# A change to a kernel

A Trainium2 kernel in Tile. Each change is traced through the code before it is run; then its result is given, and at the end why.

## The inputs

From the reference program:

~~~python
kernel_name = 'mk_seq_postln_d1_jaxref_r8_93a8d7'
~~~

The reference program's inputs, by name, type and shape:

~~~text
L0_attn_hidden_states: float32 [2, 512, 512]
L0_attn_Wq: float32 [512, 4096]
L0_attn_bq: float32 [4096]
L0_attn_Wk: float32 [512, 1024]
L0_attn_bk: float32 [1024]
L0_attn_Wv: float32 [512, 1024]
L0_attn_bv: float32 [1024]
L0_attn_Wo: float32 [4096, 512]
L0_attn_bo: float32 [512]
L0_ffn_W_base: float32 [512, 512]
L0_ffn_b_base: float32 [512]
L0_ffn_lora_A: float32 [16, 8, 512]
L0_ffn_lora_B: float32 [16, 512, 8]
L0_ffn_router_W: float32 [16, 512]
L0_ffn_router_b: float32 [16]
L0_ffn_domain_prior: float32 [16]
L0_ffn_active: int32 [4]
~~~

## The kernel

This version passes the check below.

~~~python
from contextlib import ExitStack
import concourse.bass as bass
import concourse.tile as tile
from concourse import mybir
from concourse.bass import ds, ts
from concourse.masks import make_identity
from concourse._compat import with_exitstack
F32 = mybir.dt.float32
I32 = mybir.dt.int32
AF = mybir.ActivationFunctionType
ALU = mybir.AluOpType
AX = mybir.AxisListType
P = 128
H = 32
G = 8
R = H // G
D = 128
HALF = D // 2
THETA = 10000.0
MASKED = -3.0e38
LN_EPS = 1e-5
PRIOR_EPS = 1e-12
SCALING = 2.0
@with_exitstack
def postln_layer_kernel(
    ctx: ExitStack,
    tc: tile.TileContext,
    x: bass.AP,
    Wq: bass.AP,
    bq: bass.AP,
    Wk: bass.AP,
    bk: bass.AP,
    Wv: bass.AP,
    bv: bass.AP,
    Wo: bass.AP,
    bo: bass.AP,
    W_base: bass.AP,
    b_base: bass.AP,
    lora_A: bass.AP,
    lora_B: bass.AP,
    router_W: bass.AP,
    router_b: bass.AP,
    domain_prior: bass.AP,
    active: bass.AP,
    rope: bass.AP,
    out: bass.AP,
):
    nc = tc.nc
    B, S, HID = x.shape
    NT = B * S // P
    TPB = S // P
    KC = HID // P
    E_TOT, RK, _ = lora_A.shape
    O = W_base.shape[0]
    OC = O // P
    EA = active.shape[0]
    EAR = EA * RK
    NU = G * B
    BJ = O // P
    BLK = 32
    QB = P // BLK
    UNIT = S // BLK
    VG = 2
    VN = VG * D
    SCALE = 1.0 / float(D) ** 0.5
    MIXED = NU - 2 * B
    units = [divmod(u, B) for u in range(MIXED)] + [(g, b) for b in range(B) for g in range(G - 2, G)]
    sets = list(range(G - 2)) + [g for b in range(B) for g in range(G - 2, G)]
    NSETS = len(sets)
    def unit(u):
        return units[u]
    def set_of(u):
        return u // B if u < MIXED else MIXED // B + u - MIXED
    def set_units(n):
        return [u for u in range(NU) if set_of(u) == n]
    xf = x.flatten_outer_dims()
    outf = out.flatten_outer_dims()
    const = ctx.enter_context(tc.tile_pool(name="const", bufs=1))
    wow = ctx.enter_context(tc.tile_pool(name="wow", bufs=2))
    work = ctx.enter_context(tc.tile_pool(name="work", bufs=2))
    small = ctx.enter_context(tc.tile_pool(name="small", bufs=8))
    ps_q = ctx.enter_context(tc.tile_pool(name="ps_q", bufs=1, space=bass.MemoryType.PSUM))
    ps_k = ctx.enter_context(tc.tile_pool(name="ps_k", bufs=1, space=bass.MemoryType.PSUM))
    ps_sc = ctx.enter_context(tc.tile_pool(name="ps_sc", bufs=2, space=bass.MemoryType.PSUM))
    ps_ctx = ctx.enter_context(tc.tile_pool(name="ps_ctx", bufs=1, space=bass.MemoryType.PSUM))
    ps_wo = ctx.enter_context(tc.tile_pool(name="ps_wo", bufs=1, space=bass.MemoryType.PSUM))
    dram = ctx.enter_context(tc.tile_pool(name="dram", bufs=2, space=bass.MemoryType.DRAM))
    x_sb = const.tile([P, NT, HID], F32, name="x_sb")
    rope_sb = const.tile([P, 2, S], F32, name="rope_sb")
    bqkT = const.tile([P, H + G], F32, name="bqkT")
    arT = const.tile([P, KC, EAR + EA], F32, name="arT")
    bmT = const.tile([EAR + 1, O], F32, name="bmT")
    lp_bc = const.tile([P, EA], F32, name="lp_bc")
    ident = const.tile([P, P], F32, name="ident")
    maskw = const.tile([P, S], F32, name="maskw")
    eps_sb = const.tile([P, 1], F32, name="eps_sb")
    zt = [const.tile([P, QB, TPB - 1 + par, QB, BLK], F32, name=f"zt_{par}") for par in range(2)]
    proj_stack = ExitStack()
    proj = proj_stack.enter_context(tc.tile_pool(name="proj", bufs=1))
    wts = proj_stack.enter_context(tc.tile_pool(name="wts", bufs=2))
    xT = proj.tile([P, KC, B * S], F32, name="xT")
    xs = proj.tile([P, B, 4, KC // 2, S // 2], F32, name="xs")
    setup_stack = ExitStack()
    setup = setup_stack.enter_context(tc.tile_pool(name="setup", bufs=1))
    wqk = {}
    wos = {}
    wvs = {}
    def load_k(g):
        wk_g = wts.tile([P, KC, D], F32, tag="wk_g", name=f"wk_{g}")
        nc.sync.dma_start(out=wk_g, in_=Wk[:, ts(g, D)].rearrange("(c p) n -> p c n", p=P))
        wqk["k", g] = wk_g
    def load_q(n, k):
        wq_g = wts.tile([P, KC, 2 * D], F32, tag="wq_g", name=f"wq_{n}_{k}", bufs=3)
        lo = (sets[n] * R + 2 * k) * D
        nc.sync.dma_start(out=wq_g, in_=Wq[:, lo : lo + 2 * D].rearrange("(c p) n -> p c n", p=P))
        wqk["q", n, k] = wq_g
    def load_wo(n):
        wo_g = wow.tile([P, R, HID], F32, tag="wo_g", name=f"wo_{n}")
        nc.sync.dma_start(out=wo_g, in_=Wo[ts(sets[n], R * D), :].rearrange("(r p) n -> p r n", p=P))
        wos[n] = wo_g
    def load_wv(gg):
        wv_g = wts.tile([P, KC, VN], F32, tag="wv_g", name=f"wv_{gg}", bufs=1)
        nc.sync.dma_start(out=wv_g, in_=Wv[:, ts(gg, VN)].rearrange("(c p) n -> p c n", p=P))
        bv_g = wts.tile([P, VN], F32, tag="bv_g", name=f"bv_{gg}")
        nc.sync.dma_start(out=bv_g, in_=bv[ts(gg, VN)].partition_broadcast(P))
        wvs[gg] = wv_g, bv_g
    def load_x(t, n):
        nc.sync.dma_start(
            out=x_sb[:, t : t + n, :], in_=xf[t * P : (t + n) * P, :].rearrange("(t p) n -> p t n", p=P))
    make_identity(nc, ident)
    nc.gpsimd.memset(maskw, 0.0)
    tri = setup.tile([P, QB, BLK], F32, name="tri")
    nc.gpsimd.memset(tri, 0.0)
    nc.gpsimd.affine_select(
        out=tri, in_=tri, pattern=[[-BLK, QB], [-1, BLK]], compare_op=ALU.is_ge,
        fill=MASKED, base=0, channel_multiplier=1,
    )
    for r in range(QB):
        nc.gpsimd.tensor_copy(maskw[ts(r, BLK), S - BLK :], tri[ts(r, BLK), r, :])
    nc.gpsimd.memset(eps_sb, LN_EPS)
    for z in zt:
        nc.gpsimd.memset(z, 0.0)
    bqk = setup.tile([H + G, D], F32, name="bqk")
    nc.scalar.dma_start(out=bqk[:H, :], in_=bq.rearrange("(h d) -> h d", d=D))
    nc.scalar.dma_start(out=bqk[H:, :], in_=bk.rearrange("(h d) -> h d", d=D))
    for t in range(TPB):
        load_x(t, 1)
    load_k(0)
    load_q(0, 0)
    nc.sync.dma_start(out=rope_sb, in_=rope[:, 2:4, :])
    load_q(0, 1)
    load_wv(0)
    load_x(TPB, 2)
    load_x(TPB + 2, 2)
    load_k(1)
    bo_bc = setup.tile([P, HID], F32, name="bo_bc")
    nc.sync.dma_start(out=bo_bc, in_=bo.partition_broadcast(P))
    nc.sync.dma_start(out=bmT[EAR : EAR + 1, :], in_=b_base.rearrange("(a n) -> a n", a=1))
    load_q(1, 0)
    load_wo(0)
    act_e = setup.tile([EA, 1], I32, name="act_e")
    act_er = setup.tile([EAR, 1], I32, name="act_er")
    act_p = setup.tile([P, EA], I32, name="act_p")
    act2 = active.rearrange("(a o) -> a o", o=1)
    nc.gpsimd.dma_start(out=act_e, in_=act2)
    for a in range(EA):
        nc.gpsimd.dma_start(out=act_er[ts(a, RK), :], in_=active[a : a + 1].partition_broadcast(RK))
    nc.gpsimd.dma_start(out=act_p, in_=active.partition_broadcast(P))
    lane = setup.tile([P, 1], I32, name="lane")
    nc.gpsimd.iota(lane, pattern=[[0, 1]], base=0, channel_multiplier=1)
    a_act = setup.tile([EAR, HID], F32, name="a_act")
    r_act = setup.tile([EA, HID], F32, name="r_act")
    rb_act = setup.tile([EA, 1], F32, name="rb_act")
    pr_act = setup.tile([EA, 1], F32, name="pr_act")
    b_act = setup.tile([P, EA, BJ * RK], F32, name="b_act")
    def gather_experts():
        def non_negative(idx, n, m, name):
            lift = setup.tile([n, m], I32, name=f"lift_{name}")
            nc.vector.tensor_scalar(lift, idx, 0.0, float(E_TOT), ALU.is_lt, ALU.mult)
            full = setup.tile([n, m], I32, name=f"full_{name}")
            nc.vector.tensor_tensor(full, idx, lift, ALU.add)
            return full
        full_e = non_negative(act_e, EA, 1, "e")
        full_er = non_negative(act_er, EAR, 1, "er")
        full_p = non_negative(act_p, P, EA, "p")
        rank = setup.tile([EAR, 1], I32, name="rank")
        nc.vector.tensor_single_scalar(rank, lane[:EAR, :], RK - 1, op=ALU.bitwise_and)
        idx_a = setup.tile([EAR, 1], I32, name="idx_a")
        row_a = setup.tile([EAR, 1], I32, name="row_a")
        nc.vector.tensor_scalar(row_a, full_er, float(RK), None, ALU.mult)
        nc.vector.tensor_tensor(idx_a, row_a, rank, ALU.add)
        row_b = setup.tile([P, EA], I32, name="row_b")
        nc.vector.tensor_scalar(row_b, full_p, float(P), None, ALU.mult)
        idx_b = setup.tile([P, EA], I32, name="idx_b")
        nc.vector.tensor_tensor(idx_b, row_b, lane.to_broadcast([P, EA]), ALU.add)
        def gather(dst, src, idx):
            nc.gpsimd.indirect_dma_start(
                out=dst, out_offset=None, in_=src,
                in_offset=bass.IndirectOffsetOnAxis(ap=idx, axis=0),
            )
        gather(a_act, lora_A.rearrange("e r n -> (e r) n"), idx_a)
        gather(r_act, router_W, full_e)
        gather(rb_act, router_b.rearrange("(e o) -> e o", o=1), full_e)
        gather(pr_act, domain_prior.rearrange("(e o) -> e o", o=1), full_e)
        for a in range(EA):
            gather(b_act[:, a, :], lora_B.rearrange("e (p j) r -> (e p) (j r)", j=BJ), idx_b[:, a : a + 1])
    def transpose_token_tile(dst, src, pool, tag, copy):
        tp = pool.tile([P, KC, P], F32, tag=tag, name="tp")
        for c in range(KC):
            nc.tensor.transpose(tp[:, c, :], src[:, ts(c, P)], ident)
        copy(dst, tp)
    b_jar = setup.tile([P, BJ, EA, RK], F32, name="b_jar")
    def lora_weights(step):
        if step == 0:
            ta = ps_wo.tile([P, KC, EAR], F32, tag="wx", name="ta")
            for c in range(KC):
                nc.tensor.transpose(ta[:, c, :], a_act[:, ts(c, P)], ident[:EAR, :EAR])
            nc.vector.tensor_copy(arT[:, :, :EAR], ta)
            nc.vector.tensor_copy(b_jar, b_act.rearrange("p a (j r) -> p j a r", r=RK))
        elif step == 1:
            tr = ps_wo.tile([P, KC, EA], F32, tag="wx", name="tr")
            for c in range(KC):
                nc.tensor.transpose(tr[:, c, :], r_act[:, ts(c, P)], ident[:EA, :EA])
            nc.vector.tensor_copy(arT[:, :, EAR:], tr)
        else:
            tbm = ps_wo.tile([EAR, BJ, P], F32, tag="wx", name="tbm")
            for j in range(BJ):
                nc.tensor.transpose(tbm[:, j, :], b_jar[:, j, :, :].rearrange("p a r -> p (a r)"), ident)
            nc.vector.tensor_copy(bmT[:EAR, :].rearrange("k (p j) -> k j p", j=BJ), tbm)
    pr = {}
    def prior_weights(step):
        if step == 0:
            pr_eps = setup.tile([EA, 1], F32, name="pr_eps")
            nc.vector.tensor_scalar(pr_eps, pr_act, PRIOR_EPS, None, ALU.add)
            pr["lp"] = setup.tile([EA, 1], F32, name="lp")
            nc.scalar.activation(pr["lp"], pr_eps, AF.Ln)
        elif step == 1:
            lpb = setup.tile([EA, 1], F32, name="lpb")
            nc.vector.tensor_tensor(lpb, pr["lp"], rb_act, ALU.add)
            ones = setup.tile([EA, P], F32, name="ones")
            nc.vector.memset(ones, 1.0)
            pr["rep"] = setup.tile([EA, P], F32, name="lp_rep")
            nc.vector.tensor_scalar(pr["rep"], ones, lpb, None, ALU.mult)
        else:
            pl = ps_wo.tile([P, EA], F32, tag="wx", name="pl")
            nc.tensor.matmul(pl, lhsT=pr["rep"], rhs=ident[:EA, :EA], start=True, stop=True)
            nc.vector.tensor_copy(lp_bc, pl)
    kT = {}
    qT = {}
    v_sb = {}
    ropes = {}
    psq = {}
    sc = {}
    nmax = {}
    ptile = {}
    rden = {}
    db = {}
    pT = {}
    psc = {}
    ctxT = {}
    pwo = {}
    parts = [(u, i) for u in range(NU) for i in ((2, 3, 0, 1) if u == NU - 1 else range(TPB))]
    def v_mm(gg, t, c, pool, tag):
        if c == 0:
            psq["v", gg, t] = pool.tile([P, VN], F32, tag=tag, name="pv")
        nc.tensor.matmul(
            psq["v", gg, t], lhsT=xT[:, c, ts(t, P)], rhs=wvs[gg][0][:, c, :], start=(c == 0), stop=(c == KC - 1))
    def v_out(gg, t):
        v_sb[gg, t] = work.tile([P, VN], F32, tag="v", name=f"v_{gg}_{t}", bufs=11)
        nc.vector.tensor_tensor(v_sb[gg, t], psq["v", gg, t], wvs[gg][1], ALU.add)
    in_psum = set()
    def proj_mm(key, pool, tag, wt, cols, b, c):
        if c == 0:
            psq[key] = pool.tile([P, S], F32, tag=tag, name="pp")
            in_psum.add(key)
        nc.tensor.matmul(
            psq[key], lhsT=wt[:, c, cols], rhs=xT[:, c, ts(b, S)], start=(c == 0), stop=(c == KC - 1))
    def rope_step(key, bias_col, part, dst):
        q = psq[key]
        lo, hi = slice(0, HALF), slice(HALF, P)
        b_ap = bqkT[:, bias_col : bias_col + 1]
        if part == 0:
            ropes[key] = proj.tile([P, S], F32, tag="t2", name="t2", bufs=2)
        t2 = ropes[key]
        if part == 0:
            nc.vector.scalar_tensor_tensor(
                t2[lo, :], q[hi, :], b_ap[hi, :], rope_sb[hi, 1, :], ALU.add, ALU.mult)
        elif part == 1:
            nc.vector.scalar_tensor_tensor(
                t2[hi, :], q[lo, :], b_ap[lo, :], rope_sb[lo, 1, :], ALU.add, ALU.mult)
        else:
            t1 = proj.tile([P, S], F32, tag="raw0", name="t1", bufs=2) if key in in_psum else q
            nc.vector.scalar_tensor_tensor(t1, q, b_ap, rope_sb[:, 0, :], ALU.add, ALU.mult)
            nc.gpsimd.tensor_tensor(
                dst, t1[:].rearrange("p (n s) -> p n s", s=BLK), t2[:].rearrange("p (n s) -> p n s", s=BLK), ALU.add)
    def k_mm(u, c):
        g, b = unit(u)
        proj_mm(("k", u), ps_k, "k", wqk["k", g], slice(0, D), b, c)
    def k_rope(u, part):
        if part == 0:
            kT[u] = work.tile([P, UNIT, BLK], F32, tag="kT", name=f"kT_{u}")
        rope_step(("k", u), H + unit(u)[0], part, kT[u])
    def q_mm(u, r, c, pool, tag):
        g, b = unit(u)
        proj_mm(("q", u, r), pool, tag, wqk["q", set_of(u), r // 2], ts(r % 2, D), b, c)
    CH = KC // 2
    TH = S // 2
    ws = {}
    halves = {}
    def x_sums(b, step):
        b11, b12, b21, b22 = (
            xT[:, CH * k : CH * (k + 1), b * S + a * TH : b * S + (a + 1) * TH] for k in range(2) for a in range(2))
        t1, t2, t3, t4 = (xs[:, b, k] for k in range(4))
        nc.vector.tensor_tensor(
            *((t1, b12, b11), (t2, b22, t1), (t3, b22, b12), (t4, b21, t2))[step], ALU.subtract)
    def w_block(n, k, head, c_half):
        return wqk["q", n, k][:, CH * c_half : CH * (c_half + 1), ts(head, D)]
    def strassen_sums(engine, a11, a12, a21, a22, s1, s2, s4):
        engine.tensor_tensor(s1, a21, a22, ALU.add)
        engine.tensor_tensor(s2, s1, a11, ALU.subtract)
        engine.tensor_tensor(s4, a12, s2, ALU.subtract)
        engine.tensor_tensor(a21, a11, a21, ALU.subtract)
    def w_sums(n, k):
        w = ws[n, k] = proj.tile([P, 3, CH, D], F32, tag=f"ws{k}", name=f"ws_{n}_{k}")
        strassen_sums(
            nc.gpsimd, *(w_block(n, k, h, c) for h in range(2) for c in range(2)), *(w[:, m] for m in range(3)))
    def product(ps, wt, xt, start):
        for c in range(CH):
            nc.tensor.matmul(
                ps, lhsT=wt[:, c, :], rhs=xt[:, c, :], start=start and c == 0, stop=c == CH - 1,
                skip_group_check=True)
    def q_products(u, k, step):
        n, b = set_of(u), unit(u)[1]
        key = u, k
        w = ws[n, k]
        x1, x2 = (xT[:, CH * c : CH * (c + 1), ts(b, S)] for c in range(2))
        if step == 1:
            halves[key] = {"qx": ps_q.tile([P, TH], F32, tag="qx", name="qx")}
            product(halves[key]["qx"], w_block(n, k, 0, 0), x1[:, :, :TH], True)
        elif step == 2:
            halves[key]["qy"] = ps_q.tile([P, TH], F32, tag="qy", name="qy")
            product(halves[key]["qy"], w_block(n, k, 0, 1), x2[:, :, :TH], True)
        elif step == 6:
            product(halves[key]["qx"], w[:, 1], xs[:, b, 1], False)
        elif step == 5:
            product(halves[key]["qy"], w[:, 0], xs[:, b, 0], True)
        elif step == 7:
            product(halves[key]["qx"], w_block(n, k, 1, 0), xs[:, b, 2], False)
        elif step == 4:
            product(halves[key]["qx"], w_block(n, k, 1, 1), xs[:, b, 3], False)
        else:
            product(halves[key]["qy"], w[:, 2], x2[:, :, TH:], False)
    def q_copy(u, k, name):
        if name == "c21":
            nc.scalar.copy(psq["q", u, 2 * k + 1][:, :TH], halves[u, k]["qx"])
            return
        part = halves[u, k][name] = proj.tile([P, TH], F32, tag=name, name=name)
        nc.scalar.copy(part, halves[u, k]["qx"])
    def q_sum(u, k, step):
        key = u, k
        z = halves[key]
        if step == 0:
            psq["q", u, 2 * k] = proj.tile([P, S], F32, tag="raw0", name="q0", bufs=2)
            nc.vector.tensor_tensor(psq["q", u, 2 * k][:, :TH], z["qy"], z["p1"], ALU.add)
        elif step == 2:
            psq["q", u, 2 * k + 1] = proj.tile([P, S], F32, tag="raw1", name="q1")
            nc.vector.tensor_tensor(psq["q", u, 2 * k + 1][:, TH:], z["qy"], z["u3"], ALU.add)
        else:
            nc.vector.tensor_tensor(psq["q", u, 2 * k][:, TH:], z["qy"], z["u2"], ALU.add)
    def q_rope(u, r, part):
        if u not in qT:
            qT[u] = work.tile([P, UNIT, R, BLK], F32, tag="qT", name=f"qT_{u}")
        rope_step(("q", u, r), unit(u)[0] * R + r, part, qT[u][:, :, r, :])
    def width(s):
        p, n = divmod(s, QB)
        return p, n, (parts[p][1] * QB + n + 1) * BLK
    def score(s):
        p, n, w = width(s)
        u, i = parts[p]
        sc[s] = ps_sc.tile([P, S], F32, tag="sc", name="sc")
        nc.tensor.matmul(
            sc[s][:, :w], lhsT=qT[u][:, i * QB + n].rearrange("p r s -> p (r s)"),
            rhs=kT[u][:].rearrange("p n s -> p (n s)")[:, :w], start=True, stop=True)
    def masked_max(s):
        w = width(s)[2]
        nmax[s] = small.tile([P, 1], F32, tag="nmax", name="nmax")
        nc.vector.tensor_tensor_reduce(
            sc[s][:, :w], sc[s][:, :w], maskw[:, S - w :], -SCALE, -MASKED, ALU.add, ALU.min, nmax[s])
    def exponentials(s):
        w = width(s)[2]
        ptile[s] = work.tile([P, S], F32, tag="p", name=f"p_{s}", bufs=4)
        rden[s] = small.tile([P, 1], F32, tag="den", name="den")
        nc.scalar.activation(
            ptile[s][:, :w], sc[s][:, :w], AF.Exp, bias=nmax[s], scale=-1.0, accum_out=rden[s])
    def reciprocals(s):
        nc.vector.reciprocal(rden[s], rden[s])
    def normalise(s):
        w = width(s)[2]
        nc.scalar.activation(ptile[s][:, :w], ptile[s][:, :w], AF.Copy, scale=rden[s])
    def blocks_transposed(s):
        p, n, w = width(s)
        i = parts[p][1]
        z, last = zt[i % 2], TPB - 2 + i % 2
        if i:
            nc.vector.transpose(
                z[:, :, last - i : last, n, :].rearrange("p q j s -> p j q s"), ptile[s][:, : i * P])
        nc.vector.transpose(z[:, : n + 1, last, n, :], ptile[s][:, i * P : w])
    def blocks_out(p):
        i = parts[p][1]
        z, last = zt[i % 2], TPB - 2 + i % 2
        db[p] = dram.tile([QB, BLK, R, (i + 1) * P], F32, tag=f"db{i}", name=f"db_{p}")
        for r in range(R):
            nc.sync.dma_start(
                out=db[p][:, :, r, :].rearrange("q t x -> t q x"),
                in_=z[ts(r, BLK), :, last - i : last + 1].rearrange("t q j n s -> t q (j n s)"))
    def blocks_in(p):
        i = parts[p][1]
        pT[p] = work.tile([P, R, (TPB - 1 + i % 2) * P], F32, tag=f"pT{i % 2}", name=f"pT_{p}", bufs=1)
        nc.sync.dma_start(out=pT[p][:, :, : (i + 1) * P], in_=db[p][:].rearrange("q t r x -> (q t) r x"))
    def weigh(p, j):
        u, i = parts[p]
        g, b = unit(u)
        if j == 0:
            psc[p] = ps_ctx.tile([P, R, P], F32, tag="ctx", name="pc")
        nc.tensor.matmul(
            psc[p], lhsT=v_sb[g // VG, b * TPB + j][:, ts(g % VG, D)], rhs=pT[p][:, :, ts(j, P)],
            start=(j == 0), stop=(j == i))
    def context_out(p):
        ctxT[p] = work.tile([P, R, P], F32, tag="ctxT", name=f"ctxT_{p}", bufs=3)
        nc.scalar.copy(ctxT[p], psc[p])
    NHALF = HID // 2
    wt = {}
    cs = {}
    pw = {}
    def wo_block(n, c_half, n_half):
        return wos[n][:, CH * c_half : CH * (c_half + 1), ts(n_half, NHALF)]
    def wo_sums(n, step):
        if step == 0:
            wt[n] = wow.tile([P, 3, CH, NHALF], F32, tag="wt", name=f"wt_{n}", bufs=1)
        t1, t2, t4 = (wt[n][:, m] for m in range(3))
        b11, b12, b21, b22 = (wo_block(n, c_half, n_half) for c_half in range(2) for n_half in range(2))
        nc.vector.tensor_tensor(
            *((t1, b12, b11), (t2, b22, t1), (b12, b22, b12), (t4, b21, t2))[step], ALU.subtract)
    def ctx_block(k, head, c_half):
        return ctxT[2 * k + head][:, CH * c_half : CH * (c_half + 1), :]
    def ctx_sums(k):
        c = cs[k] = work.tile([P, 3, CH, P], F32, tag="cs", name=f"cs_{k}", bufs=1)
        strassen_sums(
            nc.gpsimd, *(ctx_block(k, h, c_half) for h in range(2) for c_half in range(2)), *(c[:, n] for n in range(3)))
    def wo_products(k, step):
        n = set_of(parts[2 * k][0])
        if step == 0:
            pw[k, "x"] = ps_wo.tile([P, NHALF], F32, tag="wx", name="wx")
            product(pw[k, "x"], ctx_block(k, 0, 0), wo_block(n, 0, 0), True)
        elif step == 1:
            pw[k, "y"] = ps_wo.tile([P, NHALF], F32, tag="wy", name="wy")
            product(pw[k, "y"], ctx_block(k, 0, 1), wo_block(n, 1, 0), True)
        elif step == 2:
            product(pw[k, "x"], cs[k][:, 1], wt[n][:, 1], False)
        elif step == 3:
            product(pw[k, "y"], cs[k][:, 0], wt[n][:, 0], True)
        elif step == 4:
            product(pw[k, "x"], ctx_block(k, 1, 0), wo_block(n, 0, 1), False)
        elif step == 6:
            product(pw[k, "x"], ctx_block(k, 1, 1), wt[n][:, 2], False)
        elif step == 7:
            product(pw[k, "y"], cs[k][:, 2], wo_block(n, 1, 1), False)
    def wo_add(k, bank, head, n_half):
        u, i = parts[2 * k + head]
        into = x_sb[:, unit(u)[1] * TPB + i, ts(n_half, NHALF)]
        nc.vector.tensor_tensor(into, pw[k, bank], into, ALU.add)
    def wo_adds(k, step):
        for bank, head, n_half in {
            1: (("x", 0, 0),), 2: (("y", 0, 0),), 3: (("x", 0, 1),), 4: (("y", 1, 1),),
            5: (("x", 1, 1),), 7: (("x", 1, 0),), 8: (("y", 0, 1),),
        }.get(step, ()):
            wo_add(k, bank, head, n_half)
    def wo_mm(p, r):
        u, i = parts[p]
        if r == 0:
            pwo[p] = ps_wo.tile([P, HID], F32, tag=("wx", "wy")[p % 2], name="po")
        nc.tensor.matmul(
            pwo[p], lhsT=ctxT[p][:, r, :], rhs=wos[set_of(u)][:, r, :], start=(r == 0), stop=(r == R - 1))
    def wo_out(p):
        u, i = parts[p]
        t = unit(u)[1] * TPB + i
        nc.vector.tensor_tensor(x_sb[:, t, :], pwo[p], x_sb[:, t, :], ALU.add)
    class Norm:
        def __init__(self, pool, n, name):
            self.mv = pool.tile([P, n, 2], F32, name=f"mv_{name}")
            self.rstd = pool.tile([P, n], F32, name=f"rstd_{name}")
            self.pool = pool
        def stats(self, i, src):
            st = self.pool.tile([P, 6], F32, tag="st", name="st", bufs=2)
            nc.vector.bn_stats(st, src)
            nc.vector.bn_aggr(self.mv[:, i, :], st)
        def root(self, lo, hi):
            nc.scalar.activation(self.rstd[:, lo:hi], self.mv[:, lo:hi, 1], AF.Sqrt, bias=eps_sb)
            nc.vector.reciprocal(self.rstd[:, lo:hi], self.rstd[:, lo:hi])
        def apply(self, i, dst, src=None):
            nc.vector.tensor_scalar(
                dst, dst if src is None else src, self.mv[:, i, 0:1], self.rstd[:, i : i + 1], ALU.subtract, ALU.mult)
    class Ffn:
        def __init__(self, name, tiles, pool, small_bank):
            self.name, self.pool, self.n = name, pool, len(tiles)
            self.small_bank = small_bank
            self.where = tiles
            self.tiles = [x_sb[:, t, :] for t in tiles]
            self.norm1 = Norm(pool, self.n, f"a{name}")
            self.norm2 = Norm(pool, self.n, f"f{name}")
            self.xT, self.py, self.y = {}, {}, {}
        def own(self, shape, name):
            return self.pool.tile(shape, F32, name=f"{name}_{self.name}")
        def centre(self, i):
            self.norm1.apply(i, self.tiles[i])
        def transpose(self, i, pool, tag):
            self.xT[i] = self.pool.tile([P, KC, P], F32, tag=f"x1T{self.where[i] % TPB}", name=f"x1T_{self.where[i]}")
            transpose_token_tile(self.xT[i], self.tiles[i], pool, tag, nc.scalar.copy)
        def route(self, i):
            if i == 0:
                self.zl = self.small_bank[0].tile([P, self.n, EAR + EA], F32, tag=self.small_bank[1], name="zl")
            for c in range(KC):
                nc.tensor.matmul(
                    self.zl[:, i, :], lhsT=self.xT[i][:, c, :], rhs=arT[:, c, :],
                    start=(c == 0), stop=(c == KC - 1))
        def logits(self):
            n = self.n
            self.lg = self.own([P, n, EA], "lg")
            lp_all = lp_bc.unsqueeze(1).to_broadcast([P, n, EA])
            nc.vector.tensor_tensor(self.lg, self.zl[:, :, EAR:], lp_all, ALU.add)
            nmx = self.own([P, n], "nmx")
            nc.vector.tensor_reduce(nmx, self.lg, AX.X, ALU.max, negate=True)
            nc.vector.tensor_tensor(
                self.lg, self.lg, nmx.unsqueeze(2).to_broadcast([P, n, EA]), ALU.add)
        def alphas(self):
            n = self.n
            al = self.own([P, n, EA], "al")
            nc.scalar.activation(al, self.lg, AF.Exp)
            sm = self.own([P, n], "sm")
            nc.vector.tensor_reduce(sm, al, AX.X, ALU.add)
            nc.vector.reciprocal(sm, sm)
            nc.vector.tensor_scalar(sm, sm, SCALING, None, ALU.mult)
            nc.vector.tensor_tensor(al, al, sm.unsqueeze(2).to_broadcast([P, n, EA]), ALU.mult)
            self.zs = self.own([P, n, EA, RK], "zs")
            for i in range(n):
                nc.vector.tensor_tensor(
                    self.zs[:, i],
                    self.zl[:, i, :EAR].rearrange("p (a r) -> p a r", r=RK),
                    al[:, i, :].unsqueeze(2).to_broadcast([P, EA, RK]),
                    ALU.mult,
                )
        def ones(self):
            self.zT = self.own([EAR + 1, self.n, P], "zT")
            nc.gpsimd.memset(self.zT[EAR:, :, :], 1.0)
        def low_rank(self):
            tz = self.small_bank[0].tile([EAR, self.n, P], F32, tag=self.small_bank[1], name="tz")
            for i in range(self.n):
                nc.tensor.transpose(tz[:, i, :], self.zs[:, i].rearrange("p a r -> p (a r)"), ident)
            nc.vector.tensor_copy(self.zT[:EAR], tz)
        def base(self, i, c, pool, tag):
            if c == 0:
                self.py[i] = pool.tile([P, O], F32, tag=tag, name="py")
            nc.tensor.matmul(
                self.py[i], lhsT=self.xT[i][:, c, :], rhs=wbT[:, c, :], start=(c == 0), stop=False)
        def finish(self, i):
            nc.tensor.matmul(self.py[i], lhsT=self.zT[:, i, :], rhs=bmT, start=False, stop=True)
            t = self.where[i]
            self.y[i] = self.pool.tile([P, O], F32, tag=f"y{t % TPB}", name=f"y_{t}")
            nc.vector.tensor_tensor(self.y[i], self.py[i], self.tiles[i], ALU.add)
            self.norm2.stats(i, self.y[i])
        def residual(self, i):
            nc.tensor.matmul(self.py[i], lhsT=ident, rhs=self.tiles[i], start=False, stop=False)
        def finish_in_bank(self, i):
            t = self.where[i]
            self.y[i] = self.pool.tile([P, O], F32, tag=f"y{t % TPB}", name=f"y_{t}")
            nc.tensor.matmul(self.py[i], lhsT=self.zT[:, i, :], rhs=bmT, start=False, stop=True)
            self.norm2.stats(i, self.py[i])
        def store(self, i, src=None):
            self.norm2.apply(i, self.y[i], src)
            nc.sync.dma_start(out=outf[ts(self.where[i], P), :], in_=self.y[i])
    NP = len(parts)
    T_END = QB * NP
    T_BEGIN = -8
    LAG_CTX = 12
    LAG_WO = 21
    LAST = QB * TPB * (NU - 2)
    extra = {}
    def put(slot, f):
        extra.setdefault(slot, []).append(f)
    copies = (nc.vector.tensor_copy, nc.scalar.copy)
    def v_tile(gg, t, pool, tag):
        for c in range(KC):
            v_mm(gg, t, c, pool, tag)
    put(T_BEGIN, gather_experts)
    for n, gg, t in [(2 * t - 1, 0, TPB + t) for t in range(TPB)] + [(2 * t + 11, 1, t) for t in range(3)]:
        put(n, lambda gg=gg, t=t: v_tile(gg, t, ps_wo, "wx"))
        put(n + 1, lambda gg=gg, t=t: v_out(gg, t))
    for n in range(TPB):
        put(n, lambda n=n: x_sums(0, n))
        put(n + 12, lambda n=n: x_sums(1, n))
    for k in range(3):
        put(-4 + k, lambda k=k: prior_weights(k))
        put(12 + 2 * k, lambda k=k: lora_weights(k))
    put(1, lambda: load_q(1, 1))
    put(6, lambda: load_wv(1))
    put(9, lambda: load_wo(1))
    for t in range(NT):
        put(2 + t, lambda t=t: nc.gpsimd.tensor_tensor(x_sb[:, t, :], x_sb[:, t, :], bo_bc, ALU.add))
    def q_from(u, k):
        return UNIT * u - 25 + 8 * k
    pairs = [(n, k) for n in range(NSETS) for k in range(R // 2)]
    for m, (n, k) in enumerate(pairs):
        if n:
            put(q_from(set_units(n)[0], k) - 9, lambda n=n, k=k: w_sums(n, k))
        if m > 3:
            before, k_before = pairs[m - 3]
            put(q_from(set_units(before)[-1], k_before) + 8, lambda n=n, k=k: load_q(n, k))
    for g in range(2, G):
        put(2 * UNIT * (g - 1) - 24, lambda g=g: load_k(g))
    for gg in range(2, G // VG):
        put(4 * UNIT * (gg - 1) + 30, lambda gg=gg: load_wv(gg))
    def wo_from(u):
        return UNIT * u + LAG_WO
    for n in range(2, NSETS):
        put(wo_from(set_units(n - 2)[-1] + 1) + 1, lambda n=n: load_wo(n))
    for n in range(NSETS - 2):
        for k in range(4):
            put(wo_from(set_units(n)[0]) - 1 + k, lambda n=n, k=k: wo_sums(n, k))
    plain_at = {}
    free = LAST + LAG_WO + 1
    for p in range(NP - 2 * TPB, NP):
        free = max(free, QB * p + LAG_CTX + parts[p][1] + 2)
        for step in range(2):
            plain_at[free + step] = p, step
        free += 2
    def slot(T):
        uq, step = divmod(T + 24, UNIT)
        kq, step = divmod(step, 8)
        now = B <= uq < NU
        if now and step != 7 and step != 4:
            q_products(uq, kq, {0: 2, 1: 6, 2: 5, 3: 7, 5: 4, 6: 3}[step])
        un, kn = (uq, 1) if kq == 0 else (uq + 1, 0)
        if B <= un < NU and step == 7:
            q_products(un, kn, 1)
        plain_q = T - T_BEGIN < UNIT and divmod(T - T_BEGIN, QB)
        if plain_q:
            r, c = plain_q
            q_mm(1, r, c, *q_banks[r])
        uk, l = divmod(T + UNIT, UNIT)
        if 0 < uk < NU and l < KC:
            k_mm(uk, l)
        gv, tv = divmod(2 * (uk - 3) + (l >= 11), NT)
        gv += 1
        new_v = 0 < gv < G // VG and (gv > 1 or tv >= 3)
        if new_v and l in (7, 8, 11, 12):
            for c in range(2):
                v_mm(gv, tv, 2 * (l in (8, 12)) + c, ps_k, "k")
        kw, sw = divmod(T - LAG_WO, 8)
        products = 0 <= kw < LAST // 8
        if products:
            wo_products(kw, sw)
        plain = plain_at.get(T)
        if plain:
            p, step_o = plain
            wo_mm(p, 2 * step_o)
            wo_mm(p, 2 * step_o + 1)
        if 0 <= T < T_END:
            score(T)
        pc, j = divmod(T - LAG_CTX, QB)
        if 0 <= pc < NP and j <= parts[pc][1]:
            weigh(pc, j)
        if now and step in (0, 2, 4, 6):
            q_copy(uq, kq, ("p1", "u2", "u3", "c21")[step // 2])
        pc, j = divmod(T - 1 - LAG_CTX, QB)
        if 0 <= pc < NP and j == parts[pc][1]:
            context_out(pc)
        if 0 <= T - 3 < T_END:
            normalise(T - 3)
        if 0 <= T - 1 < T_END:
            masked_max(T - 1)
            exponentials(T - 1)
        if products:
            wo_adds(kw, sw)
        if sw == 0 and 0 < kw <= LAST // 8:
            wo_adds(kw - 1, 8)
        if now and step in (1, 5, 7):
            q_sum(uq, kq, {1: 0, 5: 2, 7: 3}[step])
        if 0 <= T - 2 < T_END:
            reciprocals(T - 2)
        if 0 <= T - 4 < T_END:
            blocks_transposed(T - 4)
            if (T - 4) % QB == QB - 1:
                blocks_out((T - 4) // QB)
        if T % QB == 1 and 0 <= T // QB - 2 < NP:
            blocks_in(T // QB - 2)
        if 0 <= (T - LAG_WO + 1) // 8 < LAST // 8 and (T - LAG_WO + 1) % 8 == 0:
            ctx_sums((T - LAG_WO + 1) // 8)
        ur, sr = divmod(T + 24 - 7, UNIT)
        kr, sr = divmod(sr, 8)
        if B <= ur < NU and sr < 6:
            q_rope(ur, 2 * kr + (sr < 3), sr % 3)
        r, part = divmod(T - T_BEGIN - QB, QB)
        if 0 <= r < R and part < 3:
            q_rope(1, r, part)
        if 0 < uk < NU and l in (KC, KC + 1, KC + 2):
            k_rope(uk, l - KC)
        if new_v and l in (10, 14):
            v_out(gv, tv)
        if plain and step_o:
            wo_out(p)
        for f in extra.pop(T, ()):
            f()
    ctx.enter_context(tc.manual_schedule())
    spare = ((ps_wo, "wx"), (ps_wo, "wy"), (ps_ctx, "ctx"), (ps_sc, "sc"))
    q_banks = ((ps_q, "qx"), (ps_q, "qy"), (ps_q, "qx"), (ps_wo, "wy"))
    for t in range(TPB):
        transpose_token_tile(xT[:, :, ts(t, P)], x_sb[:, t, :], *spare[t], copies[t % 2])
    tb = ps_sc.tile([P, H + G], F32, tag="sc", name="tb")
    nc.tensor.transpose(tb, bqk, ident[: H + G, : H + G])
    nc.vector.tensor_copy(bqkT, tb)
    for c in range(KC):
        k_mm(0, c)
    for part in range(3):
        k_rope(0, part)
    for r in range(R):
        for c in range(KC):
            q_mm(0, r, c, *q_banks[r])
        for part in range(3):
            q_rope(0, r, part)
        if r:
            v_tile(0, r - 1, ps_wo, "wx")
            v_out(0, r - 1)
    v_tile(0, R - 1, ps_wo, "wx")
    v_out(0, R - 1)
    for t in range(TPB, NT):
        transpose_token_tile(xT[:, :, ts(t, P)], x_sb[:, t, :], *spare[t % 2 + 2], nc.scalar.copy)
    T_SETUP = 20
    for T in range(T_BEGIN, T_SETUP):
        slot(T)
    setup_stack.close()
    T_PROJ = T_END - 19
    for T in range(T_SETUP, T_PROJ):
        slot(T)
    proj_stack.close()
    ffn_pool = ctx.enter_context(tc.tile_pool(name="ffn", bufs=1))
    wb_sb = ffn_pool.tile([P, OC, HID], F32, name="wb_sb")
    nc.sync.dma_start(out=wb_sb, in_=W_base.rearrange("(c p) n -> p c n", p=P))
    wbT = ffn_pool.tile([P, KC, O], F32, name="wbT")
    order = [i for u, i in parts if u == NU - 1]
    K_BANK, WX, WY = (ps_k, "k"), (ps_wo, "wx"), (ps_wo, "wy")
    QX, QY, SC = (ps_q, "qx"), (ps_q, "qy"), (ps_sc, "sc")
    f0 = [Ffn(f"0{n}", [2 * n, 2 * n + 1], ffn_pool, K_BANK) for n in range(2)]
    fa = Ffn("1a", [TPB + i for i in order[:2]], ffn_pool, K_BANK)
    fb = Ffn("1b", [TPB + order[2]], ffn_pool, WX)
    fc = Ffn("1c", [TPB + order[3]], ffn_pool, WY)
    for f in (*f0, fa, fb, fc):
        f.ones()
    E = T_END
    A = LAST + LAG_WO
    for c in range(OC):
        put(T_PROJ + 5 + c, lambda c=c: transpose_token_tile(wbT[:, :, ts(c, P)], wb_sb[:, c, :], ps_k, "k", nc.scalar.copy))
    put(A + 1, lambda: [f.norm1.root(0, 2) for f in f0])
    for n, f in enumerate(f0):
        for k in range(2):
            put(A + (-7, -6, 0, 0)[2 * n + k], lambda f=f, k=k: f.norm1.stats(k, f.tiles[k]))
            put(A + 1 + n, lambda f=f, k=k: f.centre(k))
            put(A + 3 + n, lambda f=f, k=k: f.transpose(k, *(QX, QY)[k]))
    for n, f in enumerate(f0):
        at = A + 5 + n * 8
        for k in range(2):
            put(at, lambda f=f, k=k: f.route(k))
        put(at, f.logits)
        put(at + 1, f.alphas)
        for k in range(2):
            for c in range(KC):
                put(at + 1 + 2 * k + c // 2, lambda f=f, k=k, c=c: f.base(k, c, *(QX, QY)[k]))
        put(at + 3, f.low_rank)
        for k in range(2):
            put(at + 5, lambda f=f, k=k: f.finish(k))
        put(at + 6, lambda f=f: f.norm2.root(0, 2))
        for k in range(2):
            put(at + 6, lambda f=f, k=k: f.store(k))
    put(E + 8, lambda: fa.norm1.root(0, 2))
    for k in range(2):
        put((E + 2, E + 7)[k], lambda k=k: fa.norm1.stats(k, fa.tiles[k]))
        put(E + 8, lambda k=k: fa.centre(k))
        put(E + 10, lambda k=k: fa.transpose(k, *SC))
        put(E + 11, lambda k=k: fa.route(k))
    put(E + 11, fa.logits)
    put(E + 12, fa.alphas)
    put(E + 9, lambda: (fb.norm1.stats(0, fb.tiles[0]), fb.norm1.root(0, 1), fb.centre(0)))
    put(E + 11, lambda: fb.transpose(0, *QX))
    for T in range(T_PROJ, E + 13):
        slot(T)
    for c in range(KC):
        fa.base(0, c, *SC)
    fc.norm1.stats(0, fc.tiles[0])
    fc.norm1.root(0, 1)
    fc.centre(0)
    fb.route(0)
    fb.logits()
    fb.alphas()
    fa.low_rank()
    for c in range(KC):
        fa.base(1, c, *SC)
    fc.transpose(0, *QY)
    fb.low_rank()
    fa.finish(0)
    fa.finish(1)
    fc.route(0)
    fc.logits()
    fc.alphas()
    fa.norm2.root(0, 2)
    fa.store(0)
    fa.store(1)
    for c in range(KC):
        fb.base(0, c, *QX)
    fb.finish(0)
    fc.low_rank()
    for c in range(KC):
        fc.base(0, c, *QY)
    fc.residual(0)
    fb.norm2.root(0, 1)
    fb.store(0)
    fc.finish_in_bank(0)
    fc.norm2.root(0, 1)
    fc.store(0, fc.py[0])
_INS = [
    'L0_attn_hidden_states', 'L0_attn_Wq', 'L0_attn_bq', 'L0_attn_Wk', 'L0_attn_bk', 'L0_attn_Wv',
    'L0_attn_bv', 'L0_attn_Wo', 'L0_attn_bo', 'L0_ffn_W_base', 'L0_ffn_b_base', 'L0_ffn_lora_A',
    'L0_ffn_lora_B', 'L0_ffn_router_W', 'L0_ffn_router_b', 'L0_ffn_domain_prior', 'L0_ffn_active',
]
_OUTS = [((2, 512, 512), 'float32')]
def _rope_tables(S):
    import numpy as np
    half = np.arange(HALF, dtype=np.float32) / np.float32(HALF)
    inv_freq = np.float32(1.0) / np.float32(THETA) ** half
    ang = (np.arange(S, dtype=np.float32)[None, :] * inv_freq[:, None]).astype(np.float32)
    cos = np.cos(ang.astype(np.float64))
    sin = np.sin(ang.astype(np.float64))
    c = np.concatenate([cos, cos])
    s = np.concatenate([sin, -sin])
    q = 1.0 / np.sqrt(D)
    return np.ascontiguousarray(np.stack([c * q, s * q, c, s], axis=1).astype(np.float32))
def kernel(**inputs):
    import numpy as _np
    import concourse.bacc as _bacc
    import concourse.tile as _tile
    from concourse import mybir as _mybir
    from concourse.bass_utils import run_bass_kernel_spmd as _run
    nc = _bacc.Bacc("TRN2", target_bir_lowering=False, num_devices=1)
    arrays, args = {}, []
    given = [(name, _np.ascontiguousarray(inputs[name])) for name in _INS]
    given.append(("rope_tables", _rope_tables(_OUTS[0][0][1])))
    for name, a in given:
        arrays[f"in_{name}_dram"] = a
        args.append(nc.dram_tensor(f"in_{name}_dram", a.shape, _mybir.dt.from_np(a.dtype), kind="ExternalInput").ap())
    for i, (shape, dtype) in enumerate(_OUTS):
        dt = _mybir.dt.from_np(_np.dtype(dtype))
        args.append(nc.dram_tensor(f"out_{i}_dram", shape, dt, kind="ExternalOutput").ap())
    with _tile.TileContext(nc) as tc:
        postln_layer_kernel(tc, *args)
    r = _run(nc, [arrays], core_ids=[0])
    got = tuple(r.results[0][f"out_{i}_dram"] for i in range(len(_OUTS)))
    return got[0]
~~~

## The check

Each version is built for the chip and then run in the instruction-level simulator with its race detector on. The run must end, and the outputs must be finite and agree with the reference within bounds. A version can fail by a data race, a semaphore race, a deadlock, NaN or inf, wrong values, a read of memory that it has not written, or a refusal by the build. The simulator fills memory that was never written with NaN and refuses most reads of bytes that still belong to an earlier tile. Tile gives a tile its slot at its first write; tiles of one tag take their slots in the order in which the code first writes them, while other ready work may be reordered; a deadlock over slots is found when the kernel is built.

## Change 1, to the kernel above

~~~diff
--- before.py
+++ after.py
@@ -127,8 +127,8 @@
     def load_x(t, n):
         nc.sync.dma_start(
             out=x_sb[:, t : t + n, :], in_=xf[t * P : (t + n) * P, :].rearrange("(t p) n -> p t n", p=P))
+    nc.vector.memset(maskw, 0.0)
     make_identity(nc, ident)
-    nc.gpsimd.memset(maskw, 0.0)
     tri = setup.tile([P, QB, BLK], F32, name="tri")
     nc.gpsimd.memset(tri, 0.0)
     nc.gpsimd.affine_select(
@@ -490,9 +490,10 @@
             self.mv = pool.tile([P, n, 2], F32, name=f"mv_{name}")
             self.rstd = pool.tile([P, n], F32, name=f"rstd_{name}")
             self.pool = pool
-        def stats(self, i, src):
-            st = self.pool.tile([P, 6], F32, tag="st", name="st", bufs=2)
-            nc.vector.bn_stats(st, src)
+        def stats(self, i, *srcs):
+            st = self.pool.tile([P, len(srcs), 6], F32, tag=f"st{len(srcs)}", name="st", bufs=2)
+            for k, src in enumerate(srcs):
+                nc.vector.bn_stats(st[:, k, :], src)
             nc.vector.bn_aggr(self.mv[:, i, :], st)
         def root(self, lo, hi):
             nc.scalar.activation(self.rstd[:, lo:hi], self.mv[:, lo:hi, 1], AF.Sqrt, bias=eps_sb)
@@ -514,7 +515,7 @@
         def centre(self, i):
             self.norm1.apply(i, self.tiles[i])
         def transpose(self, i, pool, tag):
-            self.xT[i] = self.pool.tile([P, KC, P], F32, tag=f"x1T{self.where[i] % TPB}", name=f"x1T_{self.where[i]}")
+            self.xT[i] = self.pool.tile([P, KC, P], F32, name=f"x1T_{self.where[i]}")
             transpose_token_tile(self.xT[i], self.tiles[i], pool, tag, nc.scalar.copy)
         def route(self, i):
             if i == 0:
@@ -565,19 +566,26 @@
         def finish(self, i):
             nc.tensor.matmul(self.py[i], lhsT=self.zT[:, i, :], rhs=bmT, start=False, stop=True)
             t = self.where[i]
-            self.y[i] = self.pool.tile([P, O], F32, tag=f"y{t % TPB}", name=f"y_{t}")
+            self.y[i] = self.pool.tile([P, O], F32, name=f"y_{t}")
             nc.vector.tensor_tensor(self.y[i], self.py[i], self.tiles[i], ALU.add)
             self.norm2.stats(i, self.y[i])
-        def residual(self, i):
-            nc.tensor.matmul(self.py[i], lhsT=ident, rhs=self.tiles[i], start=False, stop=False)
-        def finish_in_bank(self, i):
+        def half(self, i, n, pool, tag):
+            cols = ts(n, O // 2)
+            py = self.py[i, n] = pool.tile([P, O // 2], F32, tag=tag, name="ph")
+            for c in range(KC):
+                nc.tensor.matmul(py, lhsT=self.xT[i][:, c, :], rhs=wbT[:, c, cols], start=(c == 0), stop=False)
+            nc.tensor.matmul(py, lhsT=ident, rhs=self.tiles[i][:, cols], start=False, stop=False)
+            nc.tensor.matmul(py, lhsT=self.zT[:, i, :], rhs=bmT[:, cols], start=False, stop=True)
+        def store(self, i):
+            self.norm2.apply(i, self.y[i])
+            nc.sync.dma_start(out=outf[ts(self.where[i], P), :], in_=self.y[i])
+        def store_halves(self, i):
             t = self.where[i]
-            self.y[i] = self.pool.tile([P, O], F32, tag=f"y{t % TPB}", name=f"y_{t}")
-            nc.tensor.matmul(self.py[i], lhsT=self.zT[:, i, :], rhs=bmT, start=False, stop=True)
-            self.norm2.stats(i, self.py[i])
-        def store(self, i, src=None):
-            self.norm2.apply(i, self.y[i], src)
-            nc.sync.dma_start(out=outf[ts(self.where[i], P), :], in_=self.y[i])
+            y = self.pool.tile([P, O], F32, name=f"y_{t}")
+            for n, queue in enumerate((nc.sync, nc.scalar)):
+                cols = ts(n, O // 2)
+                self.norm2.apply(i, y[:, cols], self.py[i, n])
+                queue.dma_start(out=outf[ts(t, P), cols], in_=y[:, cols])
     NP = len(parts)
     T_END = QB * NP
     T_BEGIN = -8
@@ -713,6 +721,9 @@
     ctx.enter_context(tc.manual_schedule())
     spare = ((ps_wo, "wx"), (ps_wo, "wy"), (ps_ctx, "ctx"), (ps_sc, "sc"))
     q_banks = ((ps_q, "qx"), (ps_q, "qy"), (ps_q, "qx"), (ps_wo, "wy"))
+    idle = ps_sc.tile([P, 2 * P], F32, tag="sc", name="idle")
+    for _ in range(3):
+        nc.tensor.matmul(idle, lhsT=maskw[:, :P], rhs=maskw[:, : 2 * P], start=True, stop=True)
     for t in range(TPB):
         transpose_token_tile(xT[:, :, ts(t, P)], x_sb[:, t, :], *spare[t], copies[t % 2])
     tb = ps_sc.tile([P, H + G], F32, tag="sc", name="tb")
@@ -727,13 +738,15 @@
             q_mm(0, r, c, *q_banks[r])
         for part in range(3):
             q_rope(0, r, part)
-        if r:
-            v_tile(0, r - 1, ps_wo, "wx")
-            v_out(0, r - 1)
-    v_tile(0, R - 1, ps_wo, "wx")
-    v_out(0, R - 1)
-    for t in range(TPB, NT):
-        transpose_token_tile(xT[:, :, ts(t, P)], x_sb[:, t, :], *spare[t % 2 + 2], nc.scalar.copy)
+        if r == 2:
+            for t in range(TPB, NT):
+                transpose_token_tile(xT[:, :, ts(t, P)], x_sb[:, t, :], *spare[t % 2 + 2], nc.scalar.copy)
+        elif r:
+            v_tile(0, r // 2, *spare[r // 2 * 2])
+            v_out(0, r // 2)
+    for t in range(2, TPB):
+        v_tile(0, t, *spare[t % 2 * 2])
+        v_out(0, t)
     T_SETUP = 20
     for T in range(T_BEGIN, T_SETUP):
         slot(T)
@@ -744,7 +757,6 @@
     proj_stack.close()
     ffn_pool = ctx.enter_context(tc.tile_pool(name="ffn", bufs=1))
     wb_sb = ffn_pool.tile([P, OC, HID], F32, name="wb_sb")
-    nc.sync.dma_start(out=wb_sb, in_=W_base.rearrange("(c p) n -> p c n", p=P))
     wbT = ffn_pool.tile([P, KC, O], F32, name="wbT")
     order = [i for u, i in parts if u == NU - 1]
     K_BANK, WX, WY = (ps_k, "k"), (ps_wo, "wx"), (ps_wo, "wy")
@@ -758,7 +770,8 @@
     E = T_END
     A = LAST + LAG_WO
     for c in range(OC):
-        put(T_PROJ + 5 + c, lambda c=c: transpose_token_tile(wbT[:, :, ts(c, P)], wb_sb[:, c, :], ps_k, "k", nc.scalar.copy))
+        put(T_PROJ + (0, 1, 4, 5)[c], lambda c=c: nc.sync.dma_start(out=wb_sb[:, c, :], in_=W_base[ts(c, P), :]))
+        put(T_PROJ + (4, 5, 8, 9)[c], lambda c=c: transpose_token_tile(wbT[:, :, ts(c, P)], wb_sb[:, c, :], ps_k, "k", nc.scalar.copy))
     put(A + 1, lambda: [f.norm1.root(0, 2) for f in f0])
     for n, f in enumerate(f0):
         for k in range(2):
@@ -771,60 +784,80 @@
             put(at, lambda f=f, k=k: f.route(k))
         put(at, f.logits)
         put(at + 1, f.alphas)
-        for k in range(2):
+        for k in range(2 - n):
             for c in range(KC):
                 put(at + 1 + 2 * k + c // 2, lambda f=f, k=k, c=c: f.base(k, c, *(QX, QY)[k]))
         put(at + 3, f.low_rank)
-        for k in range(2):
-            put(at + 5, lambda f=f, k=k: f.finish(k))
-        put(at + 6, lambda f=f: f.norm2.root(0, 2))
-        for k in range(2):
-            put(at + 6, lambda f=f, k=k: f.store(k))
-    put(E + 8, lambda: fa.norm1.root(0, 2))
     for k in range(2):
-        put((E + 2, E + 7)[k], lambda k=k: fa.norm1.stats(k, fa.tiles[k]))
-        put(E + 8, lambda k=k: fa.centre(k))
-        put(E + 10, lambda k=k: fa.transpose(k, *SC))
-        put(E + 11, lambda k=k: fa.route(k))
-    put(E + 11, fa.logits)
-    put(E + 12, fa.alphas)
-    put(E + 9, lambda: (fb.norm1.stats(0, fb.tiles[0]), fb.norm1.root(0, 1), fb.centre(0)))
-    put(E + 11, lambda: fb.transpose(0, *QX))
-    for T in range(T_PROJ, E + 13):
+        put(A + 10, lambda k=k: f0[0].finish(k))
+        put(A + 11, lambda k=k: (k or f0[0].norm2.root(0, 2), f0[0].store(k)))
+    put(E + 2, lambda: fa.norm1.stats(0, fa.tiles[0]))
+    for T in range(T_PROJ, E + 7):
         slot(T)
+    fz = f0[1]
+    CTX = (ps_ctx, "ctx")
+    fa.norm1.stats(1, fa.tiles[1])
+    fa.norm1.root(0, 2)
+    for k in range(2):
+        fa.centre(k)
+    for r in range(R):
+        wo_mm(NP - 2, r)
+    wo_out(NP - 2)
+    for j in range(2):
+        weigh(NP - 1, j)
+    context_out(NP - 1)
     for c in range(KC):
-        fa.base(0, c, *SC)
+        fz.base(1, c, *QY)
+    fb.norm1.stats(0, fb.tiles[0])
+    fb.norm1.root(0, 1)
+    fb.centre(0)
+    for k in range(2):
+        fa.transpose(k, *SC)
+    for r in range(R):
+        wo_mm(NP - 1, r)
+    wo_out(NP - 1)
+    for k in range(2):
+        fa.route(k)
+    fb.transpose(0, *CTX)
     fc.norm1.stats(0, fc.tiles[0])
     fc.norm1.root(0, 1)
     fc.centre(0)
+    fa.logits()
+    fa.alphas()
+    for k in range(2):
+        fz.finish(k)
+    for c in range(KC):
+        fa.base(0, c, *SC)
     fb.route(0)
     fb.logits()
     fb.alphas()
+    fc.transpose(0, *CTX)
     fa.low_rank()
     for c in range(KC):
         fa.base(1, c, *SC)
-    fc.transpose(0, *QY)
     fb.low_rank()
-    fa.finish(0)
-    fa.finish(1)
     fc.route(0)
     fc.logits()
     fc.alphas()
-    fa.norm2.root(0, 2)
-    fa.store(0)
-    fa.store(1)
+    for k in range(2):
+        fa.finish(k)
+    fz.norm2.root(0, 2)
+    for k in range(2):
+        fz.store(k)
     for c in range(KC):
         fb.base(0, c, *QX)
+    fc.low_rank()
+    fa.norm2.root(0, 2)
+    for k in range(2):
+        fa.store(k)
     fb.finish(0)
-    fc.low_rank()
-    for c in range(KC):
-        fc.base(0, c, *QY)
-    fc.residual(0)
+    fc.half(0, 0, *QY)
     fb.norm2.root(0, 1)
     fb.store(0)
-    fc.finish_in_bank(0)
+    fc.half(0, 1, *CTX)
+    fc.norm2.stats(0, fc.py[0, 0], fc.py[0, 1])
     fc.norm2.root(0, 1)
-    fc.store(0, fc.py[0])
+    fc.store_halves(0)
 _INS = [
     'L0_attn_hidden_states', 'L0_attn_Wq', 'L0_attn_bq', 'L0_attn_Wk', 'L0_attn_bk', 'L0_attn_Wv',
     'L0_attn_bv', 'L0_attn_Wo', 'L0_attn_bo', 'L0_ffn_W_base', 'L0_ffn_b_base', 'L0_ffn_lora_A',
~~~

### Trace

1. Hunks in order.
- `maskw` is zeroed by `nc.vector.memset`, ahead of `make_identity`.
- `Norm.stats` takes several sources; `st` becomes [P, len, 6], tags `st1`/`st2`.
- `x1T_*` and `y_*` tiles lose their shared tags.
- `residual` and `finish_in_bank` go; `half` and `store_halves` come (PSUM [P,256], two output DMAs).
- An `idle` tile (tag `sc`) takes three matmuls on `maskw`.
- The opening V tiles and the transposes of x tiles 4–7 are reordered over `wx`, `ctx`, `sc`.
- `W_base` loads in four chunks, transposed at new slots.
- The slot loop stops at `E + 7`, and the tail is written out by hand over `qx`, `qy`, `sc`, `ctx`, `k`, `wx`, `wy`.

2. `maskw`. The memset covers [P,512]; then `nc.gpsimd.tensor_copy(maskw[ts(r, BLK), S - BLK :], ...)` writes columns 480–511. Could those be overtaken by the memset, now on another engine? Both name the same tile in program order, so Tile records the write-after-write and emits the semaphore. The idle matmuls read columns 0–127 and 0–255, which hold zeros by then.

3. `idle` is [P,256] fp32, 1 KiB, within a bank. It is never read, and its three writes are in order on PE. Tag `sc` has two slots: `idle` takes one, the transpose of x tile 3 the other, and `tb` follows when `idle` is finished. All accessors of `idle` precede `tb`, so no cycle over the slot exists.

4. `stats`. With one source, `st[:, 0, :]` holds the same six numbers as before, and `bn_aggr` reads the 1×6 tile. With two sources, each half supplies statistics on 256 elements, and the aggregate covers 512. The Trainium skill does not say how `bn_aggr` combines groups; the kernel's own use already aggregates one record's contents into mean and variance, and equal-sized halves give the same form. Each `bn_stats` has a single PSUM input, which VectorE may read.

5. Untagged tiles. Do `x1T_*` tiles all fall into one slot of a `bufs=1` pool? `mv_*`, `rstd_*` and `zT_*` are made the same way, with distinct names and no tag, and several live at once in the earlier text, so the name separates them. The cost is 8 tiles of 2 KiB per kind, 32 KiB, plus `wb_sb` and `wbT` at 8 KiB each and `zT` at 4 KiB: about 52 KiB plus small ones. The space freed is `proj` (16+16+4+4+2+6+3 = 51 KiB) plus `wts` (4+12+4+2 = 22 KiB), 73 KiB. It fits.

6. Opening loop. r=0: only Q. r=1: `spare[1 // 2 * 2]` is `wx`, V tile 0. r=2: x tiles 4–7 are transposed through `ctx`, `sc`, `ctx`, `sc`. r=3: `spare[2]`, `ctx`, V tile 1. Then t=2 uses `wx` and t=3 uses `ctx`. All four `v_sb[0, t]` are written in order 0–3, each with its `v_out` following at once. `xT` columns 0–511 were filled before; columns 512–1023 are ready before slot −8, where `q_mm(1, ...)` needs them. Every bank's last reader stands before its next first write.

7. `W_base`. T_END = 256 and T_PROJ = 237. Loads occur at 237, 238, 241, 242; transposes at 241, 242, 245, 246. Each chunk is loaded before it is read, and `W_base[ts(c, P), :]` equals the former layout. `wbT` is first read at A+6 = 251 (A = 245). Bank `k` is last used by K at 224–230 and by V before that, then by `zl` at 250: no overlap. `put` order at 241 is transpose 0, then load 2, on different chunks.

8. Are any slot entries stranded past 262? f0[0]: finish 255, root and store 256. f0[1]: `at` = 258, base(0) at 259–260, `low_rank` at 261. `fa.norm1.stats(0, ...)` is at 258. None remains.

9. Which standing slot work falls after 262? `plain_at` gives p=60 at 256–257, p=61 at 261–262, p=62 at 263–264, p=63 at 267–268. `weigh` for p=62 is at 260 with `context_out` at 261; for p=63 at 264–265 with copy at 266. Thus p=62's `wo_mm`/`wo_out`, p=63's two `weigh`s, copy, and projection are missing, and the tail writes exactly these. `blocks_out(63)` at 259 and `blocks_in(63)` at 261 are inside the loop. Nothing is doubled or lost.

10. Are tiles complete when normalised? `order` = 2, 3, 0, 1. fa uses tiles 6 and 7: `wo_out(60)` at 257 precedes stats at 258; `wo_out(61)` at 262 precedes the second. fb (tile 4) follows `wo_out(NP - 2)`; fc (tile 5) follows `wo_out(NP - 1)`.

11. Slots in the tail.
- `qx`: `fz.py[0]`, written at 259–260, lives to `fz.finish(0)`; `fb.base` on QX comes later.
- `qy`: `fz.base(1)`, `fz.finish(1)`, then `fc.half(0, 0)`.
- `ctx`: context 63, fb transpose, fc transpose, `fc.half(0, 1)`; each copied out before the next.
- `sc`: two fa transposes, then two fa bases.
- `k`: fz `tz` at 261, fa `zl` read by `alphas`, then fa `tz`.
- `wx`: projection 62, fb `zl`, fb `tz`; `wy`: projection 63, fc `zl`, fc `tz`.
Could a held tile be read after its successor's first write? In each list the last reader comes first in program order, so no cycle.

12. Routing order: `low_rank` precedes `finish` or `half` for fz, fa, fb and fc; both `finish` calls precede `root(0, 2)` for fz and fa. `ctxT` has three slots: the copy for 63 takes that of 60, last read at 257.

13. `half`: four products, identity residual and low-rank term in one group per bank, only the first with `start`. The two halves sit in different banks, so neither start clears the other's bits. `store_halves` writes disjoint columns of `y_5` and `out`; the SP and ACT queues both carry plain copies. `store` lost `src`, and no remaining caller passes it.

14. Weighing: no fault was found. The riskiest new access is the hand-written tail's use of `qx`/`qy` by `fb.base` and `fc.half` while fz still accumulates; `fz.finish(k)` above them closes it. What remains is the acceptance of the [P,2,6] statistics tile. The forecast is a pass.

Verdict before the run: it passes the check (chance of passing: 89 in 100).

### Result

The version passed the check. It also gave the right result on a Trainium2 chip.

## Why change 1 passed

A near version deadlocked:

~~~text
DeadlockException: Deadlock detected!
Tile y_6_6844 (needed by I-6845, InstTensorTensor from kernel.py::570) is waiting for a slot of tag 'y2' of pool 'ffn' (bufs=1); all of that tag's slots are held by y_2_6770.
If the tiles on a line above must be live at the same time, raise bufs= for their tag or give some of them another tag.
  line 894, in kernel: with _tile.TileContext(nc) as tc:
~~~

From that version to this one:

~~~diff
--- before.py
+++ after.py
@@ -516,5 +516,5 @@
             self.norm1.apply(i, self.tiles[i])
         def transpose(self, i, pool, tag):
-            self.xT[i] = self.pool.tile([P, KC, P], F32, tag=f"x1T{self.where[i] % TPB}", name=f"x1T_{self.where[i]}")
+            self.xT[i] = self.pool.tile([P, KC, P], F32, name=f"x1T_{self.where[i]}")
             transpose_token_tile(self.xT[i], self.tiles[i], pool, tag, nc.scalar.copy)
         def route(self, i):
@@ -567,5 +567,5 @@
             nc.tensor.matmul(self.py[i], lhsT=self.zT[:, i, :], rhs=bmT, start=False, stop=True)
             t = self.where[i]
-            self.y[i] = self.pool.tile([P, O], F32, tag=f"y{t % TPB}", name=f"y_{t}")
+            self.y[i] = self.pool.tile([P, O], F32, name=f"y_{t}")
             nc.vector.tensor_tensor(self.y[i], self.py[i], self.tiles[i], ALU.add)
             self.norm2.stats(i, self.y[i])
@@ -582,5 +582,5 @@
         def store_halves(self, i):
             t = self.where[i]
-            y = self.pool.tile([P, O], F32, tag=f"y{t % TPB}", name=f"y_{t}")
+            y = self.pool.tile([P, O], F32, name=f"y_{t}")
             for n, queue in enumerate((nc.sync, nc.scalar)):
                 cols = ts(n, O // 2)
@@ -743,8 +743,8 @@
                 transpose_token_tile(xT[:, :, ts(t, P)], x_sb[:, t, :], *spare[t % 2 + 2], nc.scalar.copy)
         elif r:
-            v_tile(0, r // 2, *spare[r // 2])
+            v_tile(0, r // 2, *spare[r // 2 * 2])
             v_out(0, r // 2)
     for t in range(2, TPB):
-        v_tile(0, t, *spare[t])
+        v_tile(0, t, *spare[t % 2 * 2])
         v_out(0, t)
     T_SETUP = 20
~~~

The easiest place to break is the `y` tiles in the hand-written tail. It calls `fz.finish(k)`, later `fa.finish(k)`, and only then `fz.norm2.root(0, 2)` and `fz.store(k)`. `fz` covers tiles 2 and 3, `fa` tiles 6 and 7, so `y_2` and `y_3` are still to be read when `y_6` and `y_7` are first written. This version writes `self.y[i] = self.pool.tile([P, O], F32, name=f"y_{t}")`, so each tile has its own slot.

The near version used `tag=f"y{t % TPB}"`, and 2 and 6 both give `y2`. Its message says that `y_6` waits for tag `y2`, bufs=1, held by `y_2`. The slot frees only after `fz.store(0)`, whose VectorE `apply` comes later in the written order, which `tc.manual_schedule()` keeps on each engine, than the `tensor_tensor` that waits, and whose output DMA needs that `apply`, so neither can go first. Only the y2 pair is named; 3 and 7 share `y3` likewise (not run alone).

The rule, from the message and from Tile's release of a slot after all accessors: a tile sharing a one-slot tag may be first written only when its predecessor's last reader can run before it. In the starting kernel the same tags were safe because both `f0` groups stored in slots, before the tail's `fa.finish`.

The trace in hindsight. The forecast was right. Step 5 decided it: distinct untagged names do not share a slot, inferred from `mv_*`, `rstd_*` and `zT_*`. It asked that of `x1T_*`, and never set `fa.finish(k)` before `fz.store(k)`, the overlap that makes separate `y` slots necessary. Step 12 noted that `finish` precedes `root`, and step 11 listed PSUM banks alone, so the real risk was closed in part. The 52 KiB against 73 KiB, slots 255 to 262 and the missing projections recount. Step 4's reading of `bn_aggr` over two records was a guess; the pass and the correct chip result settle it for this case.

To carry over. When a change moves one group's last read (here a store) past another group's first write, check every tile of a one-slot tag that the two groups share, SBUF tiles as well as PSUM banks.
